# A change to a kernel

A Trainium2 kernel in raw Bass. Each change is traced through the code before it is run; then its result is given, and at the end why.

## The inputs

From the reference program:

~~~python
kernel_name = 'mk_recurrent_d2_jaxref_r4_1934f0'
~~~

The reference program's inputs, by name, type and shape:

~~~text
L0_attn_x: float32 [8, 512, 256]
L0_attn_w_qkv: float32 [768, 256]
L0_attn_w_out: float32 [256, 256]
L0_ffn_w_gate: int32 [768, 256]
L0_ffn_w_up: int32 [768, 256]
L0_ffn_w_down: int32 [256, 768]
L1_attn_in_proj_w: float32 [256, 768]
L1_attn_in_proj_b: float32 [768]
L1_attn_short_w: float32 [256, 1, 3]
L1_attn_short_b: float32 [256]
L1_attn_fw1: float32 [1, 64]
L1_attn_fb1: float32 [64]
L1_attn_fw2: float32 [64, 128]
L1_attn_fb2: float32 [128]
L1_attn_fw3: float32 [128, 512]
L1_attn_fb3: float32 [512]
L1_attn_out_w: float32 [256, 256]
L1_attn_out_b: float32 [256]
L1_ffn_wg1: float32 [256, 64]
L1_ffn_bg1: float32 [64]
L1_ffn_wg2: float32 [64, 40]
L1_ffn_bg2: float32 [40]
L1_ffn_We: float32 [20, 256, 256]
L1_ffn_be: float32 [20, 256]
~~~

## The kernel

This version passes the check below. Parts that the changes do not touch are left out, as marked.

~~~python
import math
import numpy as np
import concourse.bass as bass
from concourse import mybir
from contextlib import ExitStack
F32 = mybir.dt.float32
F32R = mybir.dt.float32r
F16 = mybir.dt.float16
I32 = mybir.dt.int32
U32 = mybir.dt.uint32
ALU = mybir.AluOpType
ACT = mybir.ActivationFunctionType
AX = mybir.AxisListType
P = 128
B, T, C = 8, 512, 256
NT = T // P
CC = C // P
NH, HD = 16, 16
NG, GH = 4, 4
SCALE = 1.0 / math.sqrt(HD)
# ... lines 21 to 31 left out
FQ = 512
NQ = FQ // P
# ... lines 34 to 40 left out
def at_least(eng, sem, value):
    if isinstance(value, int) and value <= 0:
        return
    eng.wait_ge(sem, value)
def program(nc, x, wqkvT, woutT, wguT, wdT, wg1, bg1, wg2, bg2, winT, bin_, short, wo2, bo2, fw1, fb1, fw2, fb2,
# ... lines 46 to 51 stand in the diff
    ctx = ExitStack()
    with ctx:
        sem = lambda name: ctx.enter_context(nc.semaphore(name))
        cursor = [-(-nc.sbuf_base // 32) * 32]
        def size(shape, dt):
            n = 2 if dt == F16 else 4
            for s in shape[1:]:
                n *= s
            return -(-n // 32) * 32
        def keep(name, shape, dt=F32):
            off = cursor[0]
            cursor[0] += size(shape, dt)
            return nc.alloc_sbuf_tensor_at(name, shape, dt, offset=off)
# ... lines 65 to 70 left out
        def at(name, shape, offset, dt=F32):
            return nc.alloc_sbuf_tensor_at(name, shape, dt, offset=offset)
        ident = keep("ident", [P, P])
# ... lines 74 to 91 left out
        before = keep("before", [P, P], F16)
# ... lines 93 to 101 left out
        Wgu_at = cursor[0]
# ... lines 103 to 105 left out
        xnT_at = cursor[0]
# ... lines 107 to 110 left out
        V_at = cursor[0]
# ... lines 112 to 152 left out
        assert 4 * T * (4 + 2 * FIRST_HALF) <= 4 * GH * 1280
# ... lines 154 to 157 left out
        assert cursor[0] <= nc.sbuf_usable_end
        cursor[0] = Wqkv_at
# ... lines 160 to 165 stand in the diff
        cursor[0] = xin_at + size([P, T], F32)
        ones = keep("ones", [P, P])
        per = keep("per", [P, 12, NE])
        peri = keep("peri", [P, 2, NE], I32)
        assert cursor[0] <= xn_at
        cursor[0] = xn_at
        spread = keep("spread", [P, 2, NBLK])
# ... lines 173 to 197 stand in the diff
        cursor[0] = s2_at + size(s2.shape, F32)
        bes = at("bes", [P, NE * C], s2_at + size([P, NT, C], F32))
        look2 = at("look2", [P, B * NT * TOPK, NE], s2_at + size([P, NT, C], F32) + size([P, NE * C], F32))
# ... lines 201 to 207 stand in the diff
        assert xn2T_at + 32 + size(xbT.shape, F32) <= early_at
        assert cursor[0] <= xn2T_at + 32
        cursor[0] = early_at
        pos = keep("pos", [P, B, NT, TOPK], U32)
# ... lines 212 to 218 stand in the diff
        cursor[0] = onehot_at
        shift = keep("shift", [P, NE])
# ... lines 221 to 223 left out
        assert cursor[0] <= rank_at
        block_expert = at("block_expert", [P, NBLK], rank_at, I32)
        Wes = at("Wes", [P, NE, CC, C], wes_at)
        assert wes_at + size(Wes.shape, F32) <= nc.sbuf_usable_end
        ramp_col = ident[:, 0:1]
        w_e = sem("w_e"); b_in = sem("b_in")
        PS = ctx.enter_context(nc.psum_tensor("PS", [P, 8, T], F32))
        def f(ap):
            return ap.bitcast(F32)
        def load_experts(sp, lo, hi):
# ... lines 234 to 243 stand in the diff
            for q_ in (2 * part, 2 * part + 1):
                for kc in range(2):
                    last = pe.matmul(PS[:, bank + 2 * half + part, C * (q_ % 2):C * (q_ % 2) + C],
                                     Fwd[:, kc, P * q_:P * q_ + P], src[:, 2 * half + kc, :],
                                     start=kc == 0, stop=kc == 1)
            last.then_inc(done, 1)
        ND = 20
        def x2_of(b, m):
            return s2[:, NT * b + 2 * m:NT * b + 2 * m + 2, :].rearrange("p t c -> p (t c)")
        def products(pe, out, lhs, rhs, chunks, stop=True):
            for c in range(chunks):
# ... lines 255 to 280 stand in the diff
            pe.wait_ge(U["dstep"], ND * b + 6)
            at_least(pe, U["o_sb"], 2 * b)
            for m in range(CC):
                products(pe, PS[:, 6 + m, :], lambda c: Z[:, 0, c, P * m:P * m + P], lambda c: Inv[:, c, :], NQ,
                         stop=False)
        def back_mixed(pe, b):
            pe.wait_ge(U["dstep"], ND * (b + 1))
            for m in range(CC):
                for c in range(NQ):
                    last = pe.matmul(PS[:, 6 + m, T // 2:T], Z[:, 1, c, P * m:P * m + P], Inv[:, c, 0:T // 2],
                                     start=False, stop=c == NQ - 1, skip_group_check=True)
# ... lines 292 to 357 stand in the diff
            t = [tmp[:, n, :] for n in range(4)]
            q = [tmq[:, n, :] for n in range(4)]
            if part == 0:
                dve.wait_ge(U["vf_sb"], 4 * b + 2)
                at_least(dve, U["dstep"], ND * b)
                mul(t[0], re(0), tb(HA, 0))
                mul(t[1], im(0), tb(HB, 0))
                mul(t[2], re(0), tb(HB, 0))
# ... lines 366 to 376 left out
            if part == 3:
                mul(q[3], im(0), tb(HN, 1))
                dve.wait_ge(U["vf_sb"], 4 * b + 4)
# ... lines 380 to 387 left out
            if part == 5:
# ... lines 389 to 391 left out
                step(dve.tensor_tensor(t[2], t[2], t[3], ALU.add))
            if part == 6:
                done(17)
                step(dve.tensor_tensor(flat(Z[:, 1, 0:2, :]), q[0], t[0], ALU.add))
                done(18)
                step(dve.tensor_tensor(flat(Z[:, 1, 2:4, :]), q[2], t[2], ALU.add))
        FILTER_PARTS = 7
# ... lines 399 to 409 stand in the diff
            for n in range(2):
                dve.wait_ge(U["s_ps"], 2 * b + n + 1)
# ... lines 412 to 432 stand in the diff
            @block.sync
            def _(sp):
# ... lines 435 to 437 left out
                sp.dma_start(ident[:, :], ident_c).then_inc(w_in, 16)
# ... lines 439 to 442 left out
                sp.dma_start(bg2b[:, :], bg2.partition_broadcast(P)).then_inc(w_in, 16)
                sp.dma_start(ramp[:, :], ramp_c.partition_broadcast(P)).then_inc(w_in, 16)
# ... lines 445 to 447 left out
            def _(pool):
# ... lines 449 to 453 left out
                pool.affine_select(out=before[:, :], in_=ones16[:, :], compare_op=ALU.is_gt, fill=0.0, base=0,
                                   pattern=[[1, P]], channel_multiplier=-1)
                pool.affine_select(out=mask16[:, :], in_=mask16[:, :], compare_op=ALU.is_ge, fill=MASK, base=0,
                                   pattern=[[-1, P]], channel_multiplier=1).then_inc(w_ms, 1)
# ... lines 458 to 461 left out
            def _(act):
# ... lines 463 to 465 left out
                act.activation(ident16[:, :], ident[:, :], ACT.Copy).then_inc(w_done, 1)
# ... lines 467 to 480 left out
        S = {n: sem("s_" + n) for n in names.split()}
# ... lines 482 to 501 left out
        S["mhi"] = sem("s_mhi")
        S["stack_in"] = [sem(f"s_stack_in{g}") for g in range(NG)]
        S["spilt"] = [sem(f"s_spilt{m}") for m in range(2)]
# ... lines 505 to 508 left out
        def route_step(dve, b, n, ins, wait=True):
            ins.then_inc(S["step"], 1)
            if wait:
                dve.wait_ge(S["step"], ROUTE_STEPS * b + n)
        def ranks(dve, b, bank, part):
            if part == 0:
                dve.wait_ge(S["counted"], b + 1)
                within = PS[:, bank, 0:NE * NT].rearrange("p (t e) -> p t e", t=NT)
                route_step(dve, b, 12, dve.tensor_tensor(
                    rank[:, :, :], within, next_row[:, :].unsqueeze(1).to_broadcast([P, NT, NE]), ALU.add))
                for k in range(TOPK):
                    route_step(dve, b, 13 + k, dve.tensor_tensor(
                        onehot[:, k, :, :], onehot[:, k, :, :], rank[:, :, :], ALU.mult), wait=k > 0)
                dve.tensor_tensor(next_row[:, :], next_row[:, :], PS[:, bank, NE * NT:NE * NT + NE], ALU.add
                                  ).then_inc(S["counts_in"], 1)
            if part == 1:
                for k in range(TOPK):
                    route_step(dve, b, 15 + k, dve.tensor_reduce(
                        out=posf[:, :, k], in_=onehot[:, k, :, :], op=ALU.add, axis=AX.X), wait=k > 0)
                dve.wait_ge(S["counts_in"], b + 1)
                dve.tensor_copy(rows_now[:, :, :], posf[:, :, :])
                dve.tensor_copy(row_in[:, bass.ds(b, 1), :, :].rearrange("p o t k -> p (o t) k"), posf[:, :, :]
                                ).then_inc(S["ranked"], 1)
                dve.wait_ge(S["ranked"], b + 1)
# ... lines 533 to 537 left out
        with nc.Block() as block:
            @block.sync
            def _(sp):
# ... lines 541 to 543 left out
                def spill(b):
                    for g in range(NG):
                        at_least(sp, S["stack_in"][g], STACKED * b)
                    for m, (src, n) in enumerate(((qhl, 0), (khl, 1), (qhl, 0), (khl, 1))):
                        sp.wait_ge(S["qk_lo"], 4 * b + m + 1)
                        sp.dma_start(qk_parts[n, m // 2], f(src[:, m // 2, :, :])).then_inc(S["spilt"][m // 2], 16)
# ... lines 550 to 568 left out
                def store_T(b):
                    sp.wait_ge(S["xn2T_sb"], b + 1)
                    sp.dma_start(xn2T_parts[b], xn2T[:, :, :]).then_inc(S["xn2T_out"], 16)
                def load_res(b):
                    sp.dma_start(xres[:, :, :], x[b].rearrange("(t p) d -> p t d", p=P)).then_inc(S["xres_in"], 16)
# ... lines 574 to 579 stand in the diff
                def load_filter():
                    sp.wait_ge(S["qk_ps"], 4 * B)
                    sp.wait_ge(S["v_ps"], 2 * B)
                    for dst, src in ((fw1s[:, :], fw1), (posr[:, :], pos_c), (fb1c[:, :], fb1), (fw2s[:, :], fw2),
# ... lines 584 to 598 stand in the diff
                def sequence(b, first=False, last=False, ahead=True):
# ... lines 600 to 614 left out
                    for g in range(NG + 1):
                        if g < NG:
                            rows_of_maxima(b, g)
                        if g > 0 and not last:
# ... lines 619 to 624 stand in the diff
                    stack(0, g)
# ... lines 626 to 640 left out
                sp.dma_start(bes[:, :], be.partition_broadcast(P)).then_inc(b_in, 16)
                sp.wait_ge(S["xn2T_out"], 16 * B)
                sp.wait_ge(S["spare_clear"], 16)
                sp.wait_ge(U["wo_in"], 16)
                sp.wait_ge(U["inv_in"], 16)
            @block.tensor
            def _(pe):
# ... lines 648 to 711 left out
                def down(b, first):
                    for t in range(NT):
# ... lines 714 to 720 left out
                        for i in range(NF):
# ... lines 722 to 727 left out
                            for part in (HI, LO):
                                ins = pe.matmul(PS[:, t // 2, C * (t % 2):C * (t % 2) + C],
# ... lines 730 to 753 left out
                def counts(b, bank):
                    pe.wait_ge(S["cnt"], b + 1)
                    of = lambda t, n: cnt[:, t:t + n, :].rearrange("p t e -> p (t e)")
                    pe.matmul(PS[:, bank, 0:NE * NT], before[:, :], of(0, NT), start=True, stop=False, skip_group_check=True)
                    for t in range(1, NT + 1):
                        last = pe.matmul(PS[:, bank, NE * t:NE * NT + NE], ones16[:, :], of(0, NT + 1 - t),
                                         start=False, stop=t == NT, skip_group_check=True)
                    last.then_inc(S["counted"], 1)
# ... lines 762 to 937 left out
                sequence(0, first=True)
# ... lines 939 to 955 stand in the diff
                    last = pe.matmul(PS[:, 4, 128 * n:128 * n + NBLK], ones[:, :], spread[:, n, :], start=True, stop=True)
                last.then_inc(r_ps, 1)
            @block.scalar
            def _(act):
# ... lines 960 to 963 left out
                def split_qk(b):
                    for m in range(4):
# ... lines 966 to 969 left out
                        dst = khl if m % 2 else qhl
                        act.activation(dst[:, m // 2, HI, :], PS[:, m % 2, :], ACT.Copy).then_inc(S["qk_hi"], 1)
# ... lines 972 to 994 left out
                def gate_of_output(b, first, last):
                    if not first and not last:
                        split_x(b + 1)
                    for n in range(2):
# ... lines 999 to 1003 left out
                        act.activation(G[:, 2 * n:2 * n + 2, :].rearrange("p t e -> p (t e)"), PS[:, n, :],
                                       ACT.Silu, scale=QSCALE).then_inc(S["g_sb"], 1)
# ... lines 1006 to 1011 left out
                def route_hidden(b):
                    act.wait_ge(S["hg_ps"], b + 1)
                    act.activation(hgT[:, :], PS[:, 7, :], ACT.Gelu, bias=bg1c[:, 0:1]).then_inc(S["hg_sb"], 1)
# ... lines 1015 to 1017 left out
                def exps(b, g, j):
# ... lines 1019 to 1024 left out
                    for n, width in enumerate(WIDTH):
                        act.wait_ge(S["st_ps"], 48 * b + 3 * hd + n + 1)
                        act.activation(PT[:, g % 2, j, 512 * n:512 * n + width], PS[:, 4 + n, 0:width], ACT.Exp,
                                       scale=SCALE).then_inc(S["exped"], 1)
                def keep_heads(b, g):
                    act.wait_ge(S["pv"], NG * b + g + 1)
                    if g == 0:
                        for half in S["spilt"]:
                            act.wait_ge(half, 32 * up_to(b + 2))
# ... lines 1034 to 1048 left out
                def filter_hidden():
                    act.wait_ge(f_ps, 1)
                    act.activation(h1s[:, :], PS[0:64, 0, :], ACT.Gelu, bias=fb1c[:, 0:1]).then_inc(f_sb, 1)
                    act.wait_ge(f_ps, 2)
                    act.activation(h2s[:, :], PS[:, 1, :], ACT.Gelu, bias=fb2c[:, 0:1]).then_inc(f_sb, 1)
                def filter_spectrum():
                    for half in range(2):
                        act.wait_ge(f_ps, 4 + 2 * half)
# ... lines 1057 to 1060 left out
                        act.wait_ge(f_ps, 5 + 2 * half)
# ... lines 1062 to 1068 left out
                def sequence(b, first=False, last=False):
# ... lines 1070 to 1081 left out
                    if not last:
                        hidden(b + 1, 0)
# ... lines 1084 to 1090 stand in the diff
                        hidden(b + 1, 2)
                split_x(0)
# ... lines 1093 to 1096 left out
                keep_v(0)
                sequence(0, first=True)
# ... lines 1099 to 1114 stand in the diff
                NORM_X1 = (xres, stats2, mv2, veps2, rstd2, xn2, "ln2_var", "ln2_std", "ln2_done")
                def norm_stats(b, norm):
                    src, st, _, _, _, _, var_sem, _, _ = norm
# ... lines 1118 to 1121 left out
                    for t in range(NT):
                        last = dve.bn_stats(st[:, t, :], src[:, t, :])
                    last.then_inc(S[var_sem], 1)
                def norm_variance(b, norm):
# ... lines 1126 to 1132 left out
                    dve.tensor_scalar(ve[:, :], m_[:, :, 1], EPS, None, ALU.add).then_inc(S[var_sem], 1)
                def norm_rows(b, norm):
                    src, _, m_, _, rs, dst, _, std_sem, done_sem = norm
# ... lines 1136 to 1138 left out
                    for t in range(NT):
                        dve.tensor_scalar(dst[:, t, :], src[:, t, :], m_[:, t, 0:1], rs[:, t:t + 1],
                                          ALU.subtract, ALU.mult).then_inc(S[done_sem], 1)
# ... lines 1142 to 1149 left out
                def split_qk(b, tiles):
                    for m in tiles:
                        dve.wait_ge(S["qk_hi"], 4 * b + m + 1)
                        dst = khl if m % 2 else qhl
                        dve.tensor_tensor(dst[:, m // 2, LO, :], PS[:, m % 2, :], f(dst[:, m // 2, HI, :]),
                                          ALU.subtract).then_inc(S["qk_lo"], 1)
                def gated(b, i):
                    dve.wait_ge(S["gu_ps"], 2 * NF * b + 2 * i + 2)
                    dve.wait_ge(S["silu_sb"], NF * b + i + 1)
                    if i >= 2:
                        dve.wait_ge(S["h_hi"], NF * b + i - 1)
                        dve.wait_ge(S["h_lo"], (NF - 1) * b + i - 1)
                    dve.scalar_tensor_tensor(out=h32[:, i % 2, :], in0=PS[:, BANK[i] + 1, :], scalar=QSCALE,
                                             in1=sil[:, i % 2, :], op0=ALU.mult, op1=ALU.mult
                                             ).then_inc(S["h32_sb"], 1)
# ... lines 1165 to 1177 left out
                def route_choice(b, part):
# ... lines 1179 to 1197 left out
                    if part == 3:
                        for k in range(TOPK):
                            route_step(dve, b, 10 + k, dve.tensor_tensor(
                                onehot[:, k, :, :], ramp[:, 0:NE].unsqueeze(1).to_broadcast([P, NT, NE]),
                                chf[:, :, k].unsqueeze(2).to_broadcast([P, NT, NE]), ALU.is_equal), wait=k > 0)
# ... lines 1203 to 1319 left out
                def block_tables():
                    made = [0]
                    def step(ins):
                        made[0] += 1
                        ins.then_inc(r_dve, 1)
# ... lines 1325 to 1369 left out
                for i in range(EARLY):
                    gated(0, i)
                sequence(0, first=True)
                with dve.Fori(1, B - 2) as b:
                    sequence(b)
# ... lines 1375 to 1386 stand in the diff
                def power(b, ve, rs, var_sem, std_sem):
                    pool.wait_ge(S[var_sem], 3 * b + 3)
# ... lines 1389 to 1393 left out
                def masks(b, ahead):
                    for g in range(NG):
                        if g == NG - 1 and ahead:
                            power(b + 2, veps, rstd, "ln_var", "ln_std")
                        for j in range(GH):
                            pool.wait_ge(S["exped"], 48 * b + 3 * (GH * g + j + 1))
                            pool.tensor_tensor(idle_p[:, GH * g + j:GH * g + j + 1], neghalf[:, 0:1],
                                               neghalf[:, 0:1], ALU.mult)
                            p = PT[:, g % 2, j, :]
                            first = p[:, 0:1024].rearrange("p (a k) -> p a k", a=2)[:, :, 0:P]
                            second = p[:, 896:896 + 2 * P].rearrange("p (a k) -> p a k", a=2)
                            for blocks in (first, second):
# ... lines 1406 to 1411 stand in the diff
                    if not first:
# ... lines 1413 to 1422 stand in the diff
                        pool.wait_ge(S["spare_clear"], 16)
                        pool.wait_ge(S["ranked"], b)
                        pool.wait_ge(S["ln2_done"], NT * b)
                        pool.tensor_tensor(idle_v[:, 1:2], neghalf[:, 0:1], neghalf[:, 0:1], ALU.mult)
# ... lines 1427 to 1452 left out
        xb_in = [sem(f"xb_in{h_}") for h_ in range(AHEAD // HALF)]
        yb_out = [sem(f"yb_out{h_}") for h_ in range(2)]
        transposed = sem("e_tr_of")
        NI = NBLK // RING
        POS_PARTS = 8
        def pos_in_blocks(dve, part):
            def step(n, ins):
                ins.then_inc(U["look"], 1)
                dve.wait_ge(U["look"], n)
            flat = lambda ap: ap.rearrange("p b t k -> p (b t k)")
# ... lines 1463 to 1476 left out
            else:
                rows = flat(row_in[:, :, :, :])
# ... lines 1479 to 1486 left out
        def load_block(sp, block, after=0):
# ... lines 1488 to 1491 left out
        W = {n: sem("e_" + n + "_of") for n in "xT out kept".split()}
# ... lines 1493 to 1496 left out
        with nc.Block() as block:
            @block.sync
            def _(sp):
                sp.wait_ge(S["sent"], 128 * B)
                for n in range(NBLK):
                    load_block(sp, n, after=n - AHEAD + 1)
                    if n == AHEAD:
                        sp.dma_start(bo2b[:, :], bo2.partition_broadcast(P)).then_inc(U["wo_in"], 16)
                sp.wait_ge(U["wo_in"], 32)
                for h_ in range(2):
                    sp.wait_ge(yb_out[h_], 16 * NI)
            @block.tensor
            def _(pe):
                def transposes(i, u):
                    n = RING * i + u
                    if n % HALF == 0:
                        pe.wait_ge(xb_in[n % AHEAD // HALF], 16 * HALF * (n // AHEAD + 1))
                    at_least(pe, W["xT"], RING * i + u - HALF + 1)
                    for c in range(CC):
                        last = pe.transpose(PS[:, u % HALF, P * c:P * c + P], xb[:, n % AHEAD, P * c:P * c + P],
                                            ident[:, :])
                    last.then_inc(transposed, 1)
                def expert_of(block):
                    return pe.value_load(block_expert[0:1, bass.ds(block, 1)], min_val=0, max_val=NE - 1)
                def turn(i, last=False):
                    nonlocal expert
                    for u in range(RING):
# ... lines 1524 to 1527 left out
                        for c in range(CC):
                            ins = pe.matmul(PS[:, HALF + u % HALF, 0:C], xbT[:, u, c, :],
# ... lines 1530 to 1542 left out
            def _(act):
                def turn(i, last=False):
                    for u in range(RING):
                        act.wait_ge(transposed, RING * i + u + 1)
                        at_least(act, W["out"], RING * (i - 1) + u + 1)
                        act.activation(xbT[:, u, :, :].rearrange("p c k -> p (c k)"), PS[:, u % HALF, 0:C],
                                       ACT.Copy).then_inc(W["xT"], 1)
                        if u % HALF == HALF - 1 and RING * i + u >= RING - 1:
                            store(RING * i + u - HALF)
                def store(n):
                    h_ = n // HALF
                    act.wait_ge(W["kept"], n + 1)
                    act.dma_start(half_rows(slots_out, h_), yb[:, HALF * (h_ % 2):HALF * (h_ % 2) + HALF, :]
                                  ).then_inc(yb_out[h_ % 2], 16)
# ... lines 1557 to 1559 left out
            def _(dve):
                def turn(i, last=False):
                    for u in range(RING):
# ... lines 1563 to 1566 left out
                        dve.tensor_tensor(yb[:, u, :], PS[:, HALF + u % HALF, 0:C], bes[:, bass.ds(expert * C, C)],
                                          ALU.add).then_inc(W["kept"], 1)
# ... lines 1569 to 1581 left out
        X = {n: sem("x_" + n) for n in "idle prem acc_sb sg_sb prod out_sb".split()}
        for n in ("x1_in", "got", "stored"):
            X[n] = [sem(f"x_{n}{e}") for e in range(2)]
# ... lines 1585 to 1607 left out
        def result_rows(dve, n):
            dve.wait_ge(X["sg_sb"], n + 1)
            dve.wait_ge(U["s_sb"], 2 * (n + 1))
            dve.tensor_tensor(acc[:, n % 2, :, :], sg[:, n % 2, :, :], s2[:, NT * n:NT * n + NT, :], ALU.mult
                              ).then_inc(X["prod"], 1)
            dve.wait_ge(X["prod"], n + 1)
            dve.wait_ge(X["x1_in"][n % 2], 16 * (n // 2 + 1))
            dve.tensor_tensor(sg[:, n % 2, :, :], acc[:, n % 2, :, :], x1b[:, n % 2, :, :], ALU.add
                              ).then_inc(X["out_sb"], 1)
        with nc.Block() as block:
# ... lines 1618 to 1633 left out
            @block.scalar
# ... lines 1635 to 1673 stand in the diff
                    pool.tensor_tensor(idle_q[:, 3:4], ramp_col[:, :], ramp_col[:, :], ALU.mult
# ... lines 1675 to 1680 left out
def constants():
    half = T // 2
# ... lines 1683 to 1695 left out
def kernel(**inputs):
# ... lines 1697 to 1705 left out
    short = np.concatenate([a["L1_attn_short_w"][:, 0, :], a["L1_attn_short_b"][:, None]], axis=1)
# ... lines 1707 to 1727 left out
~~~

## The check

Each version is built for the chip and then run in the instruction-level simulator with its race detector on. The run must end, and the outputs must be finite and agree with the reference within bounds. A version can fail by a data race, a semaphore race, a deadlock, NaN or inf, wrong values, a read of memory that it has not written, or a refusal by the build. The simulator fills memory that was never written with NaN and refuses most reads of bytes that still belong to an earlier tile.

## Change 1, to the kernel above

~~~diff
--- before.py
+++ after.py
@@ -46,6 +46,7 @@
             fw3, fb3, We, be, ident_c, ramp_c, pos_c, dft_c, idft_c, out):
     x1_rows = nc.dram_tensor("x1_rows", (B, T, C), F32, kind="Internal").ap()
     xn2T_parts = nc.dram_tensor("xn2T_parts", (B, P, CC, T), F32, kind="Internal").ap()
+    conv_rows = nc.dram_tensor("conv_rows", (1, 5 * C), F32, kind="Internal").ap()
     qk_parts = nc.dram_tensor("qk_parts", (2, 2, P, 2, T), F32, kind="Internal").ap()
     slots_in = nc.dram_tensor("slots_in", (NROWS, C), F32, kind="Internal").ap()
     slots_out = nc.dram_tensor("slots_out", (NBLK * P, C), F32, kind="Internal").ap()
@@ -160,6 +161,7 @@
         fw1s = keep("fw1s", [1, 64]); posr = keep("posr", [1, T]); fb1c = keep("fb1c", [64, 1])
         fw2s = keep("fw2s", [64, P]); fb2c = keep("fb2c", [P, 1]); fw3s = keep("fw3s", [P, C])
         fb3b = keep("fb3b", [P, C]); h1s = keep("h1s", [64, T])
+        inside = keep("inside", [4, T]); taps = keep("taps", [4, C]); bias_rows = keep("bias_rows", [4, C])
         assert cursor[0] <= xin_at
         HN = at("HN", [P, 2, 2, C], Wqkv_at)
         h2s = at("h2s", [P, T], xin_at)
@@ -173,25 +175,27 @@
         col = keep("col", [P, 4])
         Fwd = at("Fwd", [P, 2, FQ], Wgu_at)
         HA = at("HA", [P, 2, 2, C], Wgu_at + size(Fwd.shape, F32))
+        Win = at("Win", [P, CC, 2 * C], Wgu_at + size(Fwd.shape, F32) + size(HA.shape, F32))
         HB = at("HB", [P, 2, 2, C], Wd_at)
         Wo2 = at("Wo2", [P, CC, C], Wd_at + size(HB.shape, F32))
         v2 = at("v2", [P, NT, C], xnT_at)
+        tap_of = at("tap_of", [P, 3, C], xnT_at + size(v2.shape, F32))
         cursor[0] = xnT_at
         look = keep("look", [P, B * NT * TOPK, NE])
         row_last = keep("row_last", [P, B, NT, TOPK])
         row_more = keep("row_more", [P, B, NT, TOPK])
         assert cursor[0] <= qs_at
         cursor[0] = qs_at
-        xT = keep("xT", [P, CC, T])
-        Win = keep("Win", [P, CC, 2 * C])
+        xT = keep("xT", [P, CC, T + 2])
+        Wv = keep("Wv", [P, 3, CC, C])
         Inv = keep("Inv", [P, NQ, FQ])
-        Vf = keep("Vf", [P, 2, NQ, C])
+        Vf0 = keep("Vf0", [P, 2, NQ, C])
         Z = keep("Z", [P, 2, NQ, C])
         tmp = keep("tmp", [P, 4, 2 * C])
         tmq = keep("tmq", [P, 4, 2 * C])
         blocks_at = cursor[0]
-        vt = keep("vt", [P, CC, T + 2])
-        cv = keep("cv", [P, 2, CC, T])
+        Vf1 = keep("Vf1", [P, 2, NQ, C])
+        Vf = (Vf0, Vf1)
         assert cursor[0] <= V_at
         s2_at = V_at
         s2 = at("s2", [P, B * NT, C], s2_at)
@@ -201,7 +205,7 @@
         o32 = at("o32", [P, CC, T], xn2T_at + 32)
         AHEAD, RING, HALF = 12, 6, 3
         xb = at("xb", [P, AHEAD, C], blocks_at)
-        assert size(xb.shape, F32) <= size(vt.shape, F32) + size(cv.shape, F32)
+        assert blocks_at + size(xb.shape, F32) <= V_at
         xbT = at("xbT", [P, RING, CC, P], xn2T_at + 32)
         yb = at("yb", [P, RING, C], xin_at)
         assert xin_at + size(yb.shape, F32) <= Wgu_at
@@ -212,7 +216,6 @@
         idle_q = keep("idle_q", [P, 4])
         assert cursor[0] <= early_at + size(mrow.shape, F32)
         cursor[0] = early_at + size(mrow.shape, F32)
-        shortc = keep("shortc", [P, CC, 4])
         binc = keep("binc", [P, 4])
         assert cursor[0] <= early_at + size(mrow.shape, F32) + size(stats.shape, F32)
         bo2b = at("bo2b", [P, C], masks_at)
@@ -234,10 +237,10 @@
             for c in range(CC):
                 sp.dma_start(Wes[:, lo:hi, c, :], We[lo:hi, P * c:P * c + P, :].rearrange("e p n -> p e n")
                              ).then_inc(w_e, 16)
-        U = {n: sem("u_" + n) for n in """xT_in win_in inv_in wo_in edges vx_ps vx_sb conv0 conv tr v2_sb vf_ps vf_sb
+        U = {n: sem("u_" + n) for n in """xT_in win_in inv_in wo_in edges vr_ps vx_ps vx_sb v2_sb vf_ps vf_sb
             dstep look y_ps o_sb s_ps s_sb""".split()}
         m_in = sem("m_in"); r_pool = sem("r_pool"); r_dve = sem("r_dve"); r_ps = sem("r_ps")
-        t_in = sem("t_in"); f_ps = sem("f_ps"); f_sb = sem("f_sb")
+        t_in = sem("t_in"); rows_out = sem("rows_out"); taps_in = sem("taps_in"); w_taps = sem("w_taps"); in_set = sem("in_set"); f_ps = sem("f_ps"); f_sb = sem("f_sb")
         h_sb = sem("h_sb"); f_cf = sem("f_cf"); h_fix = sem("h_fix")
         PLAN_STEPS = 25
         def transform_part(pe, src, bank, half, part, done):
@@ -255,26 +258,36 @@
                 last = pe.matmul(out, lhs(c), rhs(c), start=c == 0, stop=stop and c == chunks - 1,
                                  skip_group_check=not stop)
             return last
-        X_BANK = (4, 5, 0, 1)
-        def project(pe, b, tiles=range(4)):
-            pe.wait_ge(U["xT_in"], 16 * (b + 1))
-            at_least(pe, U["vf_sb"], 4 * b)
-            for m in tiles:
-                products(pe, PS[:, X_BANK[m] if b == 0 else m, :], lambda c: Win[:, c, P * m:P * m + P],
-                         lambda c: xT[:, c, :], CC).then_inc(U["vx_ps"], 1)
-        def transposes(pe, b):
-            pe.wait_ge(U["conv"], 4 * (b + 1))
-            if b > 0:
-                at_least(pe, U["s_sb"], 2 * (b - 1))
-            for t in range(NT):
-                for m in range(CC):
-                    o = C * (t % 2) + P * m
-                    last = pe.transpose(PS[:, 4 + t // 2, o:o + P], cv[:, 0, m, P * t:P * t + P], ident[:, :])
-            last.then_inc(U["tr"], 1)
-        def forward(pe, b):
-            pe.wait_ge(U["vx_sb"], 4 * (b + 1))
-            for half in range(2):
+        def rows(pe, b, tiles):
+            for t in tiles:
+                if t == 0:
+                    pe.wait_ge(U["xT_in"], 16 * (b + 1))
+                    if b == 0:
+                        pe.wait_ge(U["edges"], 1)
+                        pe.wait_ge(w_taps, 3)
+                        pe.wait_ge(in_set, 4)
+                if t % 2 == 0:
+                    at_least(pe, U["v2_sb"], 2 * (b - 1) + t // 2 + 1)
+                out = PS[:, 4 + t // 2, C * (t % 2):C * (t % 2) + C]
+                for k in range(3):
+                    for c in range(CC):
+                        pe.matmul(out, xT[:, c, P * t + k:P * t + k + P], Wv[:, k, c, :],
+                                  start=k == 0 and c == 0, stop=False)
+                last = pe.matmul(out, inside[:, P * t:P * t + P], bias_rows[:, :], start=False, stop=True)
+                if t % 2:
+                    last.then_inc(U["vr_ps"], 1)
+        def project(pe, b):
+            at_least(pe, U["vf_sb"], 4 * (b - 1) + 2)
+            for m in range(2):
+                products(pe, PS[:, m, :], lambda c: Win[:, c, C + P * m:C + P * m + P],
+                         lambda c: xT[:, c, 1:T + 1], CC).then_inc(U["vx_ps"], 1)
+        def forward(pe, b, halves=range(2)):
+            for half in halves:
                 pe.wait_ge(U["v2_sb"], 2 * b + half + 1)
+                if half == 0:
+                    pe.wait_ge(U["vx_sb"], 2 * (b + 1))
+                else:
+                    at_least(pe, U["s_sb"], 2 * (b - 1))
                 for part in range(2):
                     transform_part(pe, v2, 0, half, part, U["vf_ps"])
         def back_whole(pe, b):
@@ -292,66 +305,39 @@
                 last.then_inc(U["y_ps"], 1)
         def project_out(pe, b, last):
             pe.wait_ge(U["o_sb"], 2 * (b + 1))
-            pe.wait_ge(U["v2_sb"], 2 * (B if last else b + 2))
-            if last:
-                pe.wait_ge(U["s_sb"], 2 * b)
+            pe.wait_ge(U["vf_sb"], 4 * (B if last else b + 2))
             for t in range(NT):
                 for c in range(CC):
-                    ins = pe.matmul(PS[:, 4 + t // 2, C * (t % 2):C * (t % 2) + C],
+                    ins = pe.matmul(PS[:, 2 + t // 2, C * (t % 2):C * (t % 2) + C],
                                     o32[:, c, P * t:P * t + P], Wo2[:, c, :], start=c == 0, stop=c == CC - 1)
                 if t % 2:
                     ins.then_inc(U["s_ps"], 1)
-        def projected(act, b, tiles):
-            for m in tiles:
-                act.wait_ge(U["vx_ps"], 4 * b + m + 1)
-                if m < 2:
-                    at_least(act, U["conv"], 4 * b)
-                dst = vt[:, m, 1:T + 1] if m < 2 else x2_of(b, m - 2)
-                act.activation(dst, PS[:, X_BANK[m] if b == 0 else m, :], ACT.Identity, bias=binc[:, m:m + 1]).then_inc(U["vx_sb"], 1)
-        def first_tap(act, b):
-            for m in range(CC):
-                act.wait_ge(U["vx_sb"], 4 * b + m + 1)
-                if m == 0:
-                    at_least(act, U["tr"], b)
-                    act.wait_ge(U["edges"], 2 if b > 0 else 1)
-                act.activation(cv[:, 0, m, :], vt[:, m, 0:T], ACT.Identity, scale=shortc[:, m, 0:1],
-                               bias=shortc[:, m, 3:4]).then_inc(U["conv0"], 1)
-        def keep_v_rows(act, b):
-            act.wait_ge(U["tr"], b + 1)
-            at_least(act, U["vf_ps"], 4 * b)
-            for half in range(2):
+        def projected(act, b):
+            for m in range(2):
+                act.wait_ge(U["vx_ps"], 2 * b + m + 1)
+                act.activation(x2_of(b, m), PS[:, m, :], ACT.Identity, bias=binc[:, 2 + m:3 + m]
+                               ).then_inc(U["vx_sb"], 1)
+        def keep_v_rows(act, b, halves):
+            for half in halves:
+                act.wait_ge(U["vr_ps"], 2 * b + half + 1)
+                at_least(act, U["vf_ps"], 4 * (b - 1) + 2 * (half + 1))
                 act.activation(v2[:, 2 * half:2 * half + 2, :].rearrange("p t c -> p (t c)"), PS[:, 4 + half, :],
                                ACT.Copy).then_inc(U["v2_sb"], 1)
-        def transformed(act, b):
-            for n in range(4):
+        def transformed(act, b, halves=range(2)):
+            for n in [2 * half + part for half in halves for part in range(2)]:
                 act.wait_ge(U["vf_ps"], 4 * b + n + 1)
                 if n == 0:
-                    at_least(act, U["dstep"], ND * b)
-                act.activation(Vf[:, n // 2, 2 * (n % 2):2 * (n % 2) + 2, :].rearrange("p q c -> p (q c)"),
+                    at_least(act, U["dstep"], ND * (b - 1))
+                act.activation(Vf[b % 2][:, n // 2, 2 * (n % 2):2 * (n % 2) + 2, :].rearrange("p q c -> p (q c)"),
                                PS[:, n, :], ACT.Copy).then_inc(U["vf_sb"], 1)
-        def short_filter(dve, b):
-            for k in (1, 2):
-                for m in range(CC):
-                    if k == 1:
-                        dve.wait_ge(U["conv0"], 2 * b + m + 1)
-                        at_least(dve, U["tr"], b)
-                    else:
-                        dve.wait_ge(U["conv"], 4 * b + m + 1)
-                    if k == 2:
-                        dve.wait_ge(U["vx_sb"], 4 * b + 2)
-                        dve.wait_ge(U["edges"], 2 if b > 0 else 1)
-                    dve.scalar_tensor_tensor(out=cv[:, 2 - k, m, :], in0=vt[:, m, k:k + T],
-                                             scalar=shortc[:, m, k:k + 1],
-                                             in1=cv[:, k - 1, m, :], op0=ALU.mult, op1=ALU.add
-                                             ).then_inc(U["conv"], 1)
         def with_filter(dve, b, part):
             def step(ins):
                 ins.then_inc(U["dstep"], 1)
             def done(n):
                 dve.wait_ge(U["dstep"], ND * b + n)
             flat = lambda ap: ap.rearrange("p q c -> p (q c)")
-            re = lambda h_: flat(Vf[:, h_, 0:2, :])
-            im = lambda h_: flat(Vf[:, h_, 2:4, :])
+            re = lambda h_: flat(Vf[b % 2][:, h_, 0:2, :])
+            im = lambda h_: flat(Vf[b % 2][:, h_, 2:4, :])
             tb = lambda t_, h_: flat(t_[:, h_, :, :])
             def mul(at, a_, b_):
                 step(dve.tensor_tensor(at, a_, b_, ALU.mult))
@@ -399,11 +385,13 @@
         def filtered(dve, b):
             for part in range(FILTER_PARTS):
                 with_filter(dve, b, part)
+                if part == 3:
+                    branch_out(dve, b - 1)
         def gated(dve, b):
             for m in range(CC):
                 dve.wait_ge(U["y_ps"], 2 * b + m + 1)
                 if m == 0:
-                    dve.wait_ge(U["vx_sb"], 4 * (b + 1))
+                    dve.wait_ge(U["vx_sb"], 2 * (b + 1))
                     at_least(dve, U["s_ps"], 2 * b)
                 dve.tensor_tensor(o32[:, m, :], PS[:, 6 + m, :], x2_of(b, m), ALU.mult).then_inc(U["o_sb"], 1)
         def branch_out(dve, b):
@@ -412,21 +400,24 @@
                 if n == 0:
                     dve.wait_ge(U["o_sb"], 2 * (b + 1))
                 dve.tensor_tensor(s2[:, bass.ds(NT * b + 2 * n, 2), :],
-                                  PS[:, 4 + n, :].rearrange("p (t c) -> p t c", t=2),
+                                  PS[:, 2 + n, :].rearrange("p (t c) -> p t c", t=2),
                                   bo2b[:, :].unsqueeze(1).to_broadcast([P, 2, C]), ALU.add
                                   ).then_inc(U["s_sb"], 1)
         def next_rows_T(act, b):
-            act.dma_start(xT[:, :, :], xn2T_parts[b]).then_inc(U["xT_in"], 16)
+            act.dma_start(xT[:, :, 1:T + 1], xn2T_parts[b]).then_inc(U["xT_in"], 16)
         def pe_turn(pe, b):
             last = b == B - 1
+            if b == 0:
+                rows(pe, 1, (0, 1))
             if not last:
+                rows(pe, b + 1, (2, 3))
                 project(pe, b + 1)
             back_whole(pe, b)
             if not last:
-                transposes(pe, b + 1)
+                forward(pe, b + 1)
             back_mixed(pe, b)
-            if not last:
-                forward(pe, b + 1)
+            if b + 2 < B:
+                rows(pe, b + 2, (0, 1))
             project_out(pe, b, last)
         w_in = sem("w_in"); w_ms = sem("w_ms"); w_zero = sem("w_zero"); w_hi = sem("w_hi"); w_done = sem("w_done")
         with nc.Block() as block:
@@ -574,6 +565,11 @@
                 def rows_of_maxima(b, g):
                     sp.wait_ge(S["mrow_sb"], NG * b + g + 1)
                     sp.dma_start(f(qs[M0:M0 + 2, GH * g:GH * g + GH, :]), mrow[:, :]).then_inc(S["m_in"], 16)
+                def turn_taps():
+                    for n, src in enumerate((short[:, :, 0], short[:, :, 1], short[:, :, 3], short[:, :, 2], bin_[:, 0:CC])):
+                        sp.dma_start(conv_rows[0:1, C * n:C * n + C].rearrange("o (c p) -> p (o c)", p=P), src,
+                                     allow_slow_non_contiguous=True
+                                     ).then_inc(rows_out, 16)
                 def clear_spare():
                     sp.dma_start(slots_in.rearrange("(e r) d -> r e d", r=CAP)[0:P, :, :],
                                  nothing[:, :].unsqueeze(1).to_broadcast([P, NE, C])).then_inc(S["spare_clear"], 16)
@@ -584,15 +580,23 @@
                                      (fb2c[:, :], fb2), (fw3s[:, :], fw3),
                                      (fb3b[:, :], fb3.partition_broadcast(P))):
                         sp.dma_start(dst, src).then_inc(m_in, 16)
+                    sp.wait_ge(rows_out, 16 * 5)
+                    sp.dma_start(taps[:, :], conv_rows[0, 0:4 * C].rearrange("(k c) -> k c", c=C)).then_inc(taps_in, 16)
+                    for n, src in enumerate((conv_rows[0:1, 4 * C:5 * C], conv_rows[0:1, 4 * C:5 * C], dft_c[0:1, 0:C],
+                                             conv_rows[0:1, 4 * C:5 * C])):
+                        sp.dma_start(bias_rows[n:n + 1, :], src).then_inc(taps_in, 16)
                 def load_transform():
                     sp.wait_ge(S["gu_ps"], 2 * NF * B)
                     sp.dma_start(Fwd[:, :, :], dft_c.rearrange("(c p) n -> p c n", p=P)).then_inc(t_in, 16)
+                    sp.dma_start(Win[:, :, :], winT.rearrange("(c p) n -> p c n", p=P)).then_inc(U["win_in"], 16)
+                    sp.dma_start(tap_of[:, 0:2, :].rearrange("p k c -> p (k c)"),
+                                 conv_rows[0:1, 0:2 * C].partition_broadcast(P)).then_inc(U["win_in"], 16)
+                    sp.dma_start(tap_of[:, 2, :], conv_rows[0:1, 3 * C:4 * C].partition_broadcast(P)
+                                 ).then_inc(U["win_in"], 16)
                 def load_convolution():
                     sp.wait_ge(S["st_ps"], 48 * B)
-                    sp.dma_start(Win[:, :, :], winT.rearrange("(c p) n -> p c n", p=P)).then_inc(U["win_in"], 16)
-                    sp.dma_start(xT[:, :, :], xn2T_parts[0]).then_inc(U["xT_in"], 16)
+                    sp.dma_start(xT[:, :, 1:T + 1], xn2T_parts[0]).then_inc(U["xT_in"], 16)
                     sp.dma_start(binc[:, :], bin_).then_inc(U["win_in"], 16)
-                    sp.dma_start(shortc[:, :, :], short).then_inc(U["win_in"], 16)
                     sp.dma_start(Inv[:, :, :], idft_c.rearrange("(c p) n -> p c n", p=P)).then_inc(U["inv_in"], 16)
                     sp.wait_ge(S["down_ps"], 2 * B)
                     sp.dma_start(Wo2[:, :, :], wo2.rearrange("(c p) n -> p c n", p=P)).then_inc(U["wo_in"], 16)
@@ -619,6 +623,7 @@
                             stack(b + 1, g - 1)
                     if first:
                         clear_spare()
+                        turn_taps()
                 load_x(0)
                 spill(0)
                 for g in range(NG):
@@ -939,17 +944,15 @@
                 with pe.Fori(1, B - 1) as b:
                     sequence(b)
                 sequence(B - 1, last=True)
-                pe.wait_ge(U["win_in"], 16 * 3)
-                project(pe, 0, (0, 1))
+                rows(pe, 0, range(NT))
+                project(pe, 0)
                 route_transposes(B - 1)
-                project(pe, 0, (2,))
+                forward(pe, 0, (0,))
                 route_hidden(B - 1, B)
+                forward(pe, 0, (1,))
                 route_logits(B - 1)
-                project(pe, 0, (3,))
-                transposes(pe, 0)
-                counts(B - 1, 3)
+                counts(B - 1, 6)
                 pe.wait_ge(S["counts_in"], B)
-                forward(pe, 0)
                 pe.wait_ge(r_pool, 1)
                 pe.wait_ge(r_dve, PLAN_STEPS)
                 for n in range(2):
@@ -1084,7 +1087,7 @@
                         hidden(b + 1, 1)
                         keep_v(b + 1)
                     if last:
-                        act.wait_ge(U["win_in"], 16 * 3)
+                        act.wait_ge(U["win_in"], 16 * 4)
                     split_output(b)
                     if not last:
                         silu_of_gate(b + 1, 2)
@@ -1099,16 +1102,14 @@
                 with act.Fori(1, B - 1) as b:
                     sequence(b)
                 sequence(B - 1, last=True)
-                projected(act, 0, (0, 1))
-                first_tap(act, 0)
+                keep_v_rows(act, 0, range(2))
+                projected(act, 0)
                 keep_x1T(B - 1)
-                projected(act, 0, (2,))
                 route_hidden(B - 1)
+                transformed(act, 0, (0,))
                 route_exps(B - 1)
-                projected(act, 0, (3,))
+                transformed(act, 0, (1,))
                 next_rows_T(act, 1)
-                keep_v_rows(act, 0)
-                transformed(act, 0)
             @block.vector
             def _(dve):
                 NORM_X = (xin, stats, mv, veps, rstd, xn, "ln_var", "ln_std", "ln_done")
@@ -1375,12 +1376,11 @@
                 sequence(B - 2, ahead=False)
                 sequence(B - 1, last=True, ahead=False)
                 norm(B - 1, NORM_X1)
-                short_filter(dve, 0)
                 route_logits(B - 1)
                 for part in range(4):
                     route_choice(B - 1, part)
                 for part in range(2):
-                    ranks(dve, B - 1, 3, part)
+                    ranks(dve, B - 1, 6, part)
                 block_tables()
             @block.gpsimd
             def _(pool):
@@ -1406,6 +1406,22 @@
                                 last = pool.affine_select(out=blocks, in_=blocks, compare_op=ALU.is_ge, fill=0.0,
                                                           base=0, pattern=[[0, 2], [1, P]], channel_multiplier=-1)
                             last.then_inc(S["masked"], 1)
+                def conv_bias():
+                    pool.wait_ge(taps_in, 16 * 5)
+                    pool.memset(inside[:, :], 1.0).then_inc(in_set, 1)
+                    pool.wait_ge(in_set, 1)
+                    pool.affine_select(out=inside[:, :], in_=inside[:, :], compare_op=ALU.is_ge, fill=0.0, base=-1,
+                                       pattern=[[1, T]], channel_multiplier=1).then_inc(in_set, 1)
+                    pool.wait_ge(in_set, 2)
+                    pool.affine_select(out=inside[:, :], in_=inside[:, :], compare_op=ALU.is_ge, fill=0.0, base=T + 1,
+                                       pattern=[[-1, T]], channel_multiplier=-1).then_inc(in_set, 1)
+                    pool.tensor_tensor(bias_rows[:, :], bias_rows[:, :], taps[:, :], ALU.mult).then_inc(in_set, 1)
+                def conv_weights():
+                    pool.wait_ge(U["win_in"], 16 * 3)
+                    for k in range(3):
+                        pool.tensor_tensor(Wv[:, k, :, :], Win[:, :, 0:C],
+                                           tap_of[:, k, :].unsqueeze(1).to_broadcast([P, CC, C]), ALU.mult
+                                           ).then_inc(w_taps, 1)
                 def sequence(b, first=False, last=False, ahead=True):
                     hidden_low(b, 3)
                     hidden_low(b, 4)
@@ -1413,10 +1429,13 @@
                         power(b - 1, veps2, rstd2, "ln2_var", "ln2_std")
                     if first:
                         power(b + 1, veps, rstd, "ln_var", "ln_std")
+                    if last:
+                        conv_bias()
                     masks(b, ahead)
                     if last:
-                        pool.memset(vt[:, :, 0:1], 0.0)
-                        pool.memset(vt[:, :, T + 1:T + 2], 0.0).then_inc(U["edges"], 1)
+                        pool.memset(xT[:, :, 0:1], 0.0)
+                        pool.memset(xT[:, :, T + 1:T + 2], 0.0).then_inc(U["edges"], 1)
+                        conv_weights()
                         pool.wait_ge(S["ln_done"], NT * B)
                         pool.memset(ones[:, :], 1.0).then_inc(r_pool, 1)
                     if not first:
@@ -1635,39 +1654,30 @@
             def _(act):
                 for b in range(B):
                     last = b == B - 1
+                    if b == 0:
+                        keep_v_rows(act, 1, (0,))
                     if not last:
-                        projected(act, b + 1, (0, 1))
-                        first_tap(act, b + 1)
-                        projected(act, b + 1, (2, 3))
+                        keep_v_rows(act, b + 1, (1,))
+                        projected(act, b + 1)
                         if b + 2 < B:
                             next_rows_T(act, b + 2)
-                        keep_v_rows(act, b + 1)
+                        transformed(act, b + 1)
                     first_choice(act, b)
-                    if not last:
-                        transformed(act, b + 1)
+                    if b + 2 < B:
+                        keep_v_rows(act, b + 2, (0,))
                     silu_of_mixture(act, b)
             @block.vector
             def _(dve):
                 for b in range(B):
-                    last = b == B - 1
                     if b > 0:
                         filtered(dve, b)
-                        branch_out(dve, b - 1)
-                    if not last:
-                        short_filter(dve, b + 1)
-                    if b > 0:
                         result_rows(dve, b - 1)
-                    if not last:
-                        gated(dve, b)
+                    gated(dve, b)
                     second_choice(dve, b)
-                    if last:
-                        gated(dve, b)
-                        branch_out(dve, b)
-                        result_rows(dve, b)
+                branch_out(dve, B - 1)
+                result_rows(dve, B - 1)
             @block.gpsimd
             def _(pool):
-                pool.memset(vt[:, :, 0:1], 0.0)
-                pool.memset(vt[:, :, T + 1:T + 2], 0.0).then_inc(U["edges"], 1)
                 for n in range(B):
                     at_least(pool, X["acc_sb"], n - 1)
                     at_least(pool, X["idle"], n)
~~~

### Trace

1. Hunks, in order.
- `conv_rows` is a new DRAM scratch. `inside`, `taps` and `bias_rows` are new 4-partition SBUF tiles after `h1s`.
- `Win` moves behind `HA` in the Wgu area. `tap_of` sits behind `v2`. `xT` grows to T+2, `Wv` is new, `Vf` becomes `Vf0`/`Vf1`, and `vt`, `cv` and `shortc` go.
- Semaphores: `conv0`, `conv`, `tr` go. `vr_ps`, `rows_out`, `taps_in`, `w_taps`, `in_set` come.
- PE: `rows` uses banks 4 and 5, `project` banks 0 and 1, `forward` banks 0 to 3, `project_out` banks 2 and 3.
- `branch_out` moves into `filtered` after part 3.
- SP: `turn_taps` and the loads of taps, `Win`, `tap_of`, `binc`.
- Tail of the main block: project/forward interleaved with routing, `counts` on bank 6.
- Pool: `conv_bias`, `conv_weights`, edge memsets in `xT`.
- Last block: new ACT and DVE order.

2. Space from `qs_at`. Before: 4096 + 4096 + 5·8192 + 4128 + 8192 = 61472. After, up to `Vf1`: 4128 + 6144 + 5·8192 + 8192 = 59424. `xb` starts at 4128 + 6144 + 40960 = 51232 and ends at 63520, which is 2048 above the old end. The value of `V_at` is left out; the new assert guards it. `xb` overlaps `Vf1`, but `Vf1` serves odd b, first written in the last block, after the expert block. No fault shows.

3. Is the convolution arithmetic right? `turn_taps` stores taps 0, 1, bias, tap 2, then `bin_`. So `taps` rows are k0, k1, bias, k2. `bias_rows` is bin, bin, row 0 of the DFT, bin. The real part of DFT row 0 is cosine of zero, so ones, if the first C columns are the real part, as `re` reading `Vf[..., 0:2, :]` suggests. `inside` keeps t + p − 1 >= 0 and T + 1 − t − p >= 0: row 0 loses t = 0, row 3 loses t = 511. That is exactly the zero padding of the biased projection. `tap_of[:, 2]` reads 3C:4C, which is tap 2. The values agree.

4. `in_set` counts: memset 1, select 2, select 3, multiply 4. Pool waits for 1 and 2 between dependent instructions and PE waits for 4, the full count. `taps_in` has five DMAs and Pool waits 80, the full count. `rows_out` has five and SP waits 80. These are closed by full totals.

5. PSUM of `rows`: tile 0 opens with `start` on bank 4, six weight products and one bias product follow, then tile 1 opens with `start`. The clear of the bank's bits leaves tile 0's finished data, as the Trainium skill's PSUM page says only bits are cleared. `vr_ps` rises after tile 1. Sound.

6. Last block, b = 0. `rows(1,(0,1))` waits `v2_sb` >= 1, and the main block has left 2. `project(1)` needs `vf_sb` >= 2, `forward(1)` needs `v2_sb` 3 and 4 and `vx_sb` 4, `project_out(0)` needs `vf_sb` >= 8. ACT supplies `keep_v_rows(1)`, `projected(1)`, `transformed(1)` in that order. DVE does `gated(0)` and `second_choice(0)`. Trip b = 1: `forward(2)` half 1 needs `s_sb` >= 2, from `branch_out(0)` inside `filtered(1)` after part 3, whose `s_ps` came from `project_out(0)`. `transformed(2)` waits `dstep` >= 20 for `Vf0`. At b = 7 `project_out` needs `vf_sb` 32. No cycle in the shown waits.

7. Banks 2 and 3: `project_out(b)` writes after `vf_sb` 4(b+2), so after ACT drained `forward(b+1)`. `forward(b+2)` half 1 waits `s_sb` 2(b+1), so `branch_out(b)` has read. Ordered.

8. `xT` reload: `next_rows_T(b+2)` follows `projected(b+1)` on ACT, which waited for `vx_ps`. PE completes matmuls in order, so `rows(b+1)` has read. The edge columns are outside the DMA's 1:T+1 and stay zero.

9. Does Pool write `xT` edges and `Wv` too early over `qs`? The final `masks` waits `exped` 48·8, which follows the last `st_ps`. Ordered for the score operands.

10. Does `conv_weights` really wait for its inputs? `pool.wait_ge(U["win_in"], 16 * 3)`. The increments of `win_in` are `Win`, `tap_of[:, 0:2]` and `tap_of[:, 2]` from `load_transform`, and `binc` from `load_convolution`: four DMAs, 64 in all. ACT waits `16 * 4`, so the fourth is known to share it. Before the change the wait of 48 covered all three; now 48 is a partial count.

11. Is `binc` held back until Pool has passed? `load_convolution` waits only `S["st_ps"]` 48·B, then issues `xT` and `binc`. `load_transform` shows no wait on its own DMAs. Pool reaches its wait only after `exped` 48·B, so `binc` may be in flight or landed by then. Its 16 can stand in for 16 of `tap_of`'s. The Trainium skill's DMA page says that two DMAs in flight on one semaphore can fill each other's count, and that same-queue completion is not FIFO. The SP lines between the two calls are left out; no printed line orders them.

12. The surrounding code gives each partly awaited stream its own semaphore: `stack_in` per g, `spilt` per half, `xb_in` per half, `x1_in` per parity. `win_in` breaks that pattern, and a missed wait would let Pool read `Win` or `tap_of` before landing.

13. A second place: `project(0)` now writes banks 0 and 1 before `route_transposes(B - 1)`. The old code used banks 4 and 5 first and reached bank 0 only after those transposes. `down` writes `PS[:, t // 2, ...]`, banks 0 and 1. In `project(0)` the wait is `at_least(U["vf_sb"], -2)`, which is nothing; `rows(0)` waits on `xT_in`, `edges`, `w_taps`, `in_set`. The reader's call and any PE wait at the end of `sequence` are left out, so this stays a possible bank race.

14. Ranking: the `win_in` wait comes first in time, since `rows(0)` depends on `w_taps`, and its four increments are all printed. The bank 0 and 1 conflict comes later and rests partly on unseen lines. The forecast is a semaphore race at Pool's wait for 48 on `win_in`, with a PSUM data race next most likely.

Verdict before the run: it fails with a semaphore race (chance of passing: 24 in 100).

### Result

The version failed with a semaphore race.

~~~text
SemaphoreRace: Pool (I-5083) waits for semaphore $103 u_win_in >= 48, which can be met by SP (I-549) (incremented it to 16), SP (I-550) (incremented it to 32), SP (I-551) (incremented it to 48) and also by SP (I-550) (incremented it to 32), SP (I-551) (incremented it to 48), SP (I-563) (incremented it to 64): on hardware the wait may pass after either.
~~~

## Trying a fix

Steps 10 and 11 found this. In the message, I-549 to I-551 are the three DMAs of `load_transform`, and I-563, which lifts `u_win_in` to 64, is the `binc` load; it can stand in for I-549. A repair can give `binc` a count of its own.

~~~diff
--- before.py
+++ after.py
@@ -238,5 +238,5 @@
                 sp.dma_start(Wes[:, lo:hi, c, :], We[lo:hi, P * c:P * c + P, :].rearrange("e p n -> p e n")
                              ).then_inc(w_e, 16)
-        U = {n: sem("u_" + n) for n in """xT_in win_in inv_in wo_in edges vr_ps vx_ps vx_sb v2_sb vf_ps vf_sb
+        U = {n: sem("u_" + n) for n in """xT_in win_in binc_in inv_in wo_in edges vr_ps vx_ps vx_sb v2_sb vf_ps vf_sb
             dstep look y_ps o_sb s_ps s_sb""".split()}
         m_in = sem("m_in"); r_pool = sem("r_pool"); r_dve = sem("r_dve"); r_ps = sem("r_ps")
@@ -597,5 +597,5 @@
                     sp.wait_ge(S["st_ps"], 48 * B)
                     sp.dma_start(xT[:, :, 1:T + 1], xn2T_parts[0]).then_inc(U["xT_in"], 16)
-                    sp.dma_start(binc[:, :], bin_).then_inc(U["win_in"], 16)
+                    sp.dma_start(binc[:, :], bin_).then_inc(U["binc_in"], 16)
                     sp.dma_start(Inv[:, :, :], idft_c.rearrange("(c p) n -> p c n", p=P)).then_inc(U["inv_in"], 16)
                     sp.wait_ge(S["down_ps"], 2 * B)
@@ -1088,5 +1088,5 @@
                         keep_v(b + 1)
                     if last:
-                        act.wait_ge(U["win_in"], 16 * 4)
+                        act.wait_ge(U["binc_in"], 16)
                     split_output(b)
                     if not last:
~~~

`win_in` now totals 48 and Pool waits for all of it; PE reads `Win` only after `w_taps` 3, which Pool raises past that wait. ACT reads `binc` after its own full 16. One more semaphore is used. The main risk is the second suspicion: `project(0)` writes banks 0 and 1 before `route_transposes(B - 1)`, and its order against the reader of `down(B - 1)` rests on left-out lines. Chance of passing: 70 in 100.

The patched version passed the check.

The run confirms that a separate count for `binc` removes the semaphore race; it also shows no race on banks 0 and 1, the risk that the forecast had to leave to left-out lines. The patch cures the fault: Pool's 48 and ACT's 16 are both full counts. It adds no order between the loads, and ACT no longer waits itself for the three DMAs that `load_transform` counts on `win_in`. Those three are not all of `load_transform`, as the try's wording has it: it also issues the load of `Fwd`, which raises `t_in`. The patched version was not run on a chip.

## Why change 1 failed

An increment that a wait for at least a count leaves out is safe when it is ordered after the wait, or after the increments that the wait counted. The `binc` increment was ordered after neither. The check enforces this, and the Trainium skill's DMA page supports it: DMAs in flight on one semaphore can fill each other's count. A chip could therefore be harmed by a stale weight read (not run). Before the change, PE and ACT each waited for 48, which was the full count.

The trace in hindsight. The verdict was right, and steps 10 and 11 decided it.

Step 12 is false in "gives each partly awaited stream its own semaphore": `U["wo_in"]` carries two DMAs, and SP waits on it at 16 and then 32. That one is safe because `bo2b` is issued on SP only after the wait for 16.

Step 13's bank doubt rested on left-out lines. The patched version leaves `project(0)` on banks 0 and 1 unchanged and passes, so the simulator finds no such race there.

To carry over. When a DMA load moves so that a wait covers only part of a semaphore's increments, add up every DMA on it: if one outside the waited set can be in flight before the wait passes, it needs a semaphore of its own or an ordering, or the wait has to take the full count.
